# Transformer layer with causal attention and a quantised gated feed-forward block

A Trainium2 kernel in raw Bass, and a series of changes to it. Each change is traced through the code, then its result is given.

The attention phase runs 8 batches of 32 heads. For each head the tensor engine writes scores into one of two `ps_s` banks, the vector engine adds the mask and takes the row minimum (the query weights carry a negative scale), the scalar engine applies Exp, and the transposed probabilities are split into high and low halves for the product with `v_parts`. Projections of the next batch and the output projection of the previous one are placed between the heads by `FILL`, and many buffers are rings of two slots. The feed-forward phase rebuilds weights from codes with eight straight lines (the seven of `LINES` and the slope `LEFT_LAST`) joined by min and max, splits them into halves and runs gate, up and down matmuls over pairs of weight tiles. Inside each phase's block, the order between engines comes from semaphore counts that each engine's stream waits for.

## The inputs

The reference program's inputs, by name, type and shape:

~~~text
L0_attn_x: float32 [8, 256, 512]
L0_attn_Wq: float32 [512, 512]
L0_attn_bq: float32 [512]
L0_attn_Wk: float32 [512, 512]
L0_attn_bk: float32 [512]
L0_attn_Wv: float32 [512, 512]
L0_attn_bv: float32 [512]
L0_attn_Wo: float32 [512, 512]
L0_attn_bo: float32 [512]
L0_ffn_gate_q: int32 [1792, 512]
L0_ffn_gate_absmax: float32 [14336]
L0_ffn_up_q: int32 [1792, 512]
L0_ffn_up_absmax: float32 [14336]
L0_ffn_down_q: int32 [512, 1792]
L0_ffn_down_absmax: float32 [14336]
~~~

## The kernel

This version passes the check below. Parts that the changes do not touch are left out, as marked.

~~~python
from contextlib import ExitStack
import numpy as np
import concourse.bass as bass
from concourse import mybir
ALU = mybir.AluOpType
ACT = mybir.ActivationFunctionType
AX_X = mybir.AxisListType.X
F32 = mybir.dt.float32
F32R = mybir.dt.float32r
F16 = mybir.dt.float16
BF16 = mybir.dt.bfloat16
P = 128
B, L, D, H = 8, 256, 512, 32
HD = D // H
M = 1792
KT = D // P
QT = L // P
TILES = B * QT
PAIRS = H // 2
GROUPS = H // 4
CAUSAL = P + L
VW = 3 * HD + 1
VS = VW + 1
PSCALE = 2048.0
BIG = 1.0e30
EPS = 1e-5
MT = M // P
MPAIRS = MT // 2
CHUNK = 4 * P
CHUNKS = TILES // 4
UNITS = 6
LEFT = [(0.30380722880363464, 1.1266505718231201), (0.1301555633544922, 0.12570475041866302),
        (0.09966795146465302, 0.01456246618181467)]
LEFT_LAST = 0.09105003625154495
RIGHT = [(0.08134990185499191, -0.0017695986898615956), (0.0918029397726059, -0.0292965117841959),
         (0.12190717458724976, -0.16882602870464325), (0.2770431637763977, -1.2163453102111816)]
LINES = LEFT + RIGHT
ZERO_CODE = 7.0
FILL = {s: [] for s in range(H)}
for n, task in enumerate([("qk", 0, 2), ("qk", 1, 2), ("qk", 2, 2), ("qk", 3, 2), ("o", 0, 0), ("o", 0, 1),
                          ("qk", 4, 2), ("qk", 5, 2), ("o", 1, 0), ("o", 1, 1), ("qk", 6, 2), ("qk", 7, 2),
                          ("v", 0, 0), ("v", 0, 1), ("v", 1, 0), ("v", 1, 1)]):
    FILL[2 * n + 1].append(task)
FILL[4] += [("aT", 0, 2), ("aT", 1, 2)]
for g in range(PAIRS - 2):
    FILL[4 + 2 * g].append(("stack", g, 2))
FILL[31] += [("stack", PAIRS - 2, 2), ("stack", PAIRS - 1, 2)]
def tasks_of(first, last):
    steps, flat = {}, []
    for s in range(H):
        steps[s] = []
        for kind, n, half in FILL[s]:
            if (kind in ("aT", "o") and first) or (kind in ("qk", "stack", "v") and last):
                continue
            if half != 1:
                flat.append((kind, n))
            steps[s].append((kind, n, half, flat.index((kind, n))))
    return steps, flat
def attention_phase(nc, y, ident, x_t, x_tok, w_t, b_qk, b_v, b_o):
    with ExitStack() as ctx:
        def sb(name, shape, dt):
            return ctx.enter_context(nc.sbuf_tensor(name, shape, dt))
        def sem(name):
            return ctx.enter_context(nc.semaphore(name))
# ... lines 65 to 94 left out
        ps_s = [ctx.enter_context(nc.psum_tensor(f"ps_s{i}", [P, 512], F32)) for i in range(2)]
        ps_t = [ctx.enter_context(nc.psum_tensor(f"ps_t{i}", [P, 512], F32)) for i in range(2)]
        ps_o = [ctx.enter_context(nc.psum_tensor(f"ps_o{i}", [P, 512], F32)) for i in range(2)]
        ps_x = [ctx.enter_context(nc.psum_tensor(f"ps_x{i}", [P, 512], F32)) for i in range(2)]
# ... lines 99 to 120 left out
        def w_scale(w):
            return -1.0 / 4.0 if w == 0 else 1.0
        def evacuated(kind, n, b):
            return {"qk": (qk_lo_done, 8 * (b + 1) + n + 1), "stack": (stack_copied, 16 * (b + 1) + n + 1),
                    "v": (v_summed, 2 * (b + 1) + n + 1), "aT": (at_lo_done, 2 * (b - 1) + n + 1),
                    "o": (z_done, 2 * (b - 1) + n + 1)}[kind]
        START = [("qk", n) for n in range(4)]
        for f in range(KT):
            START += [("stack", g) for g in range(4 * f, 4 * f + 4)]
            START += [("qk", n) for n in (2 * f + 4, 2 * f + 5) if n < 2 * KT]
        START += [("v", t) for t in range(QT)]
        block = ctx.enter_context(nc.Block())
        @block.sync
        def _(sp):
            sp.dma_start(x_in[:], x_t[0]).then_inc(x_loaded, 16)
            for w in range(4):
                sp.dma_start(stage[:, w], w_t[w]).then_inc(w_loaded[w], 16)
                if w == 0:
                    sp.dma_start(bqk[:], b_qk).then_inc(b_loaded, 16)
                    sp.dma_start(bv[:], b_v.to_broadcast([P, D])).then_inc(b_loaded, 16)
                    sp.dma_start(bo[:], b_o.to_broadcast([P, D])).then_inc(b_loaded, 16)
            sp.wait_ge(x_lo_done, 1)
            sp.dma_start(x_in[:], x_t[1]).then_inc(x_loaded, 16)
            sp.wait_ge(w_lo_done, 4)
            sp.dma_start(y[:].rearrange("p (t n) -> p t n", t=TILES), x_tok).then_inc(tok_loaded, 16)
            with sp.Fori(2, B) as b:
                sp.wait_ge(x_lo_done, b)
                sp.dma_start(x_in[:], x_t[bass.ds(b, 1)].rearrange("a p k n -> p (a k) n")).then_inc(x_loaded, 16)
        @block.gpsimd
        def _(pool):
            nc.gpsimd.memset(sel[:].bitcast(F32), 0.0).then_inc(sel_zero, 1)
            nc.gpsimd.memset(ident[:], 0.0).then_inc(ident_zero, 1)
            nc.gpsimd.memset(mask[:], 0.0).then_inc(mask_zero, 1)
            for n, value in enumerate((EPS, -0.5, 1.5)):
                nc.gpsimd.memset(consts[:, n:n + 1], value).then_inc(consts_done, 1)
            pool.wait_ge(consts_done, 3)
            nc.gpsimd.memset(v_parts[:, :, :, :, 3 * HD:VW], 1.0).then_inc(ones_done, 1)
            pool.wait_ge(sel_zero, 1)
            for kind, copies in ((0, slice(0, 4, 2)), (1, slice(1, 4, 2)), (2, slice(0, 2)), (3, slice(2, 4))):
                for pair in range(4):
                    for c in range(4)[copies]:
# ... lines 162 to 165 left out
                        ).then_inc(sel_done, 1)
            pool.wait_ge(ident_zero, 1)
            nc.gpsimd.affine_select(out=ident[:], in_=ident[:], compare_op=ALU.not_equal, fill=1.0, base=0,
                                    pattern=[[-1, P]], channel_multiplier=1).then_inc(ident_done, 1)
            pool.wait_ge(mask_zero, 1)
            nc.gpsimd.affine_select(out=mask[:, P:L], in_=mask[:, P:L], compare_op=ALU.is_ge, fill=BIG, base=0,
                                    pattern=[[-1, P]], channel_multiplier=1).then_inc(mask_done, 1)
            pool.wait_ge(b_loaded, 48)
            def v_rest_step(b, par, t):
                if not (isinstance(b, int) and 2 * b + t == 0):
                    pool.wait_ge(v3_done, 2 * b + t)
                pool.wait_ge(v1_done, 2 * b + t + 1)
                nc.gpsimd.tensor_tensor(v_rest[:].rearrange("p (h d) -> p h d", h=H),
                                        v_sum[:].rearrange("p (h d) -> p h d", h=H),
                                        v_parts[:, par, t, :, 0:HD], ALU.subtract).then_inc(v_rest_done, 1)
                pool.wait_ge(v2_done, 2 * b + t + 1)
                nc.gpsimd.tensor_tensor(v_parts[:, par, t, :, 2 * HD:3 * HD],
                                        v_rest[:].rearrange("p (h d) -> p h d", h=H),
                                        v_parts[:, par, t, :, HD:2 * HD], ALU.subtract).then_inc(v3_done, 1)
            def normalise_heads(b, g):
                pool.wait_ge(o_sum_done, 8 * b + g + 1)
                out = att[:, :, 4 * g * HD:4 * (g + 1) * HD].rearrange("p t (h d) -> p t h d", h=4)
                inv = o_inv[:].rearrange("p (t h) -> p t h", t=QT).unsqueeze(3).to_broadcast([P, QT, 4, HD])
                nc.gpsimd.tensor_tensor(out, o_sum[:].rearrange("p (t h) d -> p t h d", t=QT), inv,
                                        ALU.mult).then_inc(att_done, 1)
            def add_bo(b):
                for t in range(QT):
                    cols = y[:, bass.ds((2 * b + t) * D, D)]
                    nc.gpsimd.tensor_tensor(cols, cols, bo[:], ALU.add).then_inc(bo_added, 1)
            def root(b, t):
                rstd_steps(nc, pool, moments, rs, consts, moments_done, 2 * b + t + 1, pool_step, RSTD_STEPS * (2 * b + t),
                           rs_done)
            def batch(b, par, first, last):
                for s in range(H):
                    if s == 0:
                        add_bo(b)
                    if s == 2 and not first:
                        normalise_heads(b - 1, GROUPS - 1)
                    if s >= 6 and s % 4 == 2:
                        normalise_heads(b, (s - 6) // 4)
                    if s == 13 and not first:
                        root(b - 1, 0)
                    if s == 21 and not first:
                        root(b - 1, 1)
                    if s in (27, 31) and not last:
                        v_rest_step(b + 1, 1 - par, (s - 27) // 4)
# ... lines 212 to 223 left out
        def _(act):
            def split_x(b):
                act.wait_ge(x_loaded, 16 * b + 16)
                if not (isinstance(b, int) and b == 0):
                    act.wait_ge(v_done, 2 * b)
                nc.scalar.activation(x_hi[:], x_in[:], ACT.Copy).then_inc(x_hi_done, 1)
            def evacuate(kind, n, bank, b, par):
                if kind == "qk":
                    f, w = n // 2, n % 2
                    act.wait_ge(qk_done, 8 * b + n + 1)
                    if not (isinstance(b, int) and b == 0 and f < 2):
                        act.wait_ge(stack_done, 16 * b + 4 * (f - 2) + 4)
                    nc.scalar.activation(qk_hi[:, f % 2, w], ps_x[bank][:, 0:L], ACT.Identity,
                                         bias=bqk[:, KT * w + f:KT * w + f + 1]).then_inc(qk_hi_done, 1)
                elif kind == "stack":
                    act.wait_ge(stack_done, 16 * b + n + 1)
                    nc.scalar.activation(stack[:, n], ps_x[bank][:], ACT.Copy).then_inc(stack_copied, 1)
                elif kind == "v":
                    act.wait_ge(v_summed, 2 * b + n + 1)
                    nc.scalar.activation(v_parts[:, par, n, :, 0:HD], v_sum[:].rearrange("p (h d) -> p h d", h=H),
                                         ACT.Copy).then_inc(v1_done, 1)
                elif kind == "aT":
                    act.wait_ge(at_done, 2 * b + n + 1)
                    nc.scalar.activation(at_hi[:, n], ps_x[bank][:], ACT.Copy).then_inc(at_hi_done, 1)
            def v2_step(b, par, t):
                act.wait_ge(v_rest_done, 2 * b + t + 1)
                nc.scalar.activation(v_parts[:, par, t, :, HD:2 * HD], v_rest[:].rearrange("p (h d) -> p h d", h=H),
                                     ACT.Copy).then_inc(v2_done, 1)
            def high_halves(head):
                act.wait_ge(pt_done, head + 1)
                if not (isinstance(head, int) and head < 2):
                    act.wait_ge(pv_done, head - 1)
                return nc.scalar.activation
            def batch(b, par, first, last):
                steps, flat = tasks_of(first, last)
                for s in range(H):
                    act.wait_ge(masked_done, 32 * b + s + 1)
                    if not (first and s < 2):
                        act.wait_ge(pt_done, 32 * b + s - 1)
                    for t, cols in ((0, slice(0, P)), (1, slice(P, CAUSAL))):
                        last_exp = nc.scalar.activation(probs[:, s % 2, cols], masked[:, s % 2, cols], ACT.Exp,
                                                        bias=low[:, s % 2, t:t + 1], scale=-1.0)
                    last_exp.then_inc(probs_done, 1)
                    if s == 0 and not last:
                        split_x(b + 1)
                    for kind, n, half_, k in steps[s]:
                        if half_:
                            evacuate(kind, n, k % 2, b - 1 if kind in ("aT", "o") else b + 1,
                                     1 - par)
                    if not (first and s == 0):
                        high_halves(32 * b + s - 1)(pt_hi[:, (s - 1) % 2], ps_t[(s - 1) % 2][:, 0:CAUSAL], ACT.Copy,
                                                    scale=PSCALE).then_inc(pt_hi_done, 1)
                    if s in (27, 31) and not last:
                        v2_step(b + 1, 1 - par, (s - 27) // 4)
            for w in range(4):
                act.wait_ge(w_loaded[w], 16)
                nc.scalar.activation(w_hi[:, w], stage[:, w], ACT.Copy, scale=w_scale(w)).then_inc(w_hi_done, 1)
                if w == 0:
                    split_x(0)
                    act.wait_ge(b_loaded, 48)
                    nc.scalar.activation(bqk[:, 0:KT], bqk[:, 0:KT], ACT.Copy, scale=w_scale(0)).then_inc(bq_done, 1)
            act.wait_ge(bq_done, 1)
            act.wait_ge(ones_done, 1)
# ... lines 287 to 294 left out
            batch(B - 1, 1, False, True)
            high_halves(32 * B - 1)(pt_hi[:, 1], ps_t[1][:, 0:CAUSAL], ACT.Copy, scale=PSCALE).then_inc(pt_hi_done, 1)
            for t in range(QT):
                evacuate("aT", t, t, B - 1, 0)
        @block.vector
        def _(dve):
            heads = dve.alloc_register("heads")
            dve.reg_mov(heads, 0)
            def split_x(b):
                dve.wait_ge(x_hi_done, b + 1)
                nc.vector.tensor_tensor(x_lo[:], x_in[:], x_hi[:].bitcast(F32), ALU.subtract).then_inc(x_lo_done, 1)
            def evacuate(kind, n, bank, b):
                if kind == "qk":
                    f, w = n // 2, n % 2
                    dve.wait_ge(qk_hi_done, 8 * b + n + 1)
                    nc.vector.scalar_tensor_tensor(
                        qk_lo[:, f % 2, w], ps_x[bank][:, 0:L], bqk[:, KT * w + f:KT * w + f + 1],
                        qk_hi[:, f % 2, w].bitcast(F32), ALU.add, ALU.subtract).then_inc(qk_lo_done, 1)
                elif kind == "v":
                    dve.wait_ge(v_done, 2 * b + n + 1)
                    if not (isinstance(b, int) and b == 0 and n == 0):
                        dve.wait_ge(v_rest_done, 2 * b + n)
                    nc.vector.tensor_tensor(v_sum[:], ps_x[bank][:], bv[:], ALU.add).then_inc(v_summed, 1)
                elif kind == "aT":
                    dve.wait_ge(at_hi_done, 2 * b + n + 1)
                    nc.vector.tensor_tensor(at_lo[:, n], ps_x[bank][:], at_hi[:, n].bitcast(F32),
                                            ALU.subtract).then_inc(at_lo_done, 1)
                elif kind == "o":
                    dve.wait_ge(o_done, 2 * b + n + 1)
                    dve.wait_ge(bo_added, 2 * b + n + 1)
                    cols = y[:, bass.ds((2 * b + n) * D, D)]
                    nc.vector.tensor_tensor(cols, ps_x[bank][:], cols, ALU.add).then_inc(z_done, 1)
            def layernorm(b, t, stage_):
                cols = y[:, bass.ds((2 * b + t) * D, D)]
                if stage_ == 0:
                    dve.wait_ge(tok_loaded, 16)
                    dve.wait_ge(z_done, 2 * b + t + 1)
                    nc.vector.bn_stats(stats[:], cols).then_inc(stats_done, 1)
                elif stage_ == 1:
                    dve.wait_ge(tok_loaded, 16)
                    dve.wait_ge(stats_done, 2 * b + t + 1)
                    nc.vector.bn_aggr(moments[:], stats[:]).then_inc(moments_done, 1)
                else:
                    dve.wait_ge(rs_done, 2 * b + t + 1)
                    nc.vector.tensor_scalar(cols, cols, moments[:, 0:1], rs[:, 3:4], ALU.subtract,
                                            ALU.mult).then_inc(x1_done, 1)
            def sum_heads(b, g):
# ... lines 342 to 346 left out
                nc.vector.tensor_reduce(o_sum[:], out[:, :, 0:3 * HD].rearrange("p h (c d) -> p h d c", c=3),
                                        axis=AX_X, op=ALU.add).then_inc(o_sum_done, 1)
            def low_halves(head, ring):
                dve.wait_ge(pt_hi_done, head + 1)
                nc.vector.scalar_tensor_tensor(pt_lo[:, ring], ps_t[ring][:, 0:CAUSAL], PSCALE, pt_hi[:, ring],
                                               ALU.mult, ALU.subtract).then_inc(pt_lo_done, 1)
            def batch(b, par, first, last):
                steps, flat = tasks_of(first, last)
                for s in range(H):
                    dve.reg_add(heads, heads, 1)
                    dve.wait_ge(mask_done, 1)
                    dve.wait_ge(scores_done, heads)
                    for t, cols, part in ((0, slice(0, P), slice(P, L)), (1, slice(P, CAUSAL), slice(0, L))):
                        last_min = nc.vector.tensor_tensor_reduce(
                            out=masked[:, s % 2, cols], in0=ps_s[s % 2][:, cols], in1=mask[:, part], scale=1.0,
                            scalar=3.0e38, op0=ALU.add, op1=ALU.min, accum_out=low[:, s % 2, t:t + 1])
                    last_min.then_inc(masked_done, 1)
                    if s == 0 and not last:
                        split_x(b + 1)
                    if s == 2 and not first:
                        sum_heads(b - 1, GROUPS - 1)
                    if s >= 6 and s % 4 == 2:
                        sum_heads(b, (s - 6) // 4)
                    for kind, n, half_, k in steps[s]:
                        if half_:
                            evacuate(kind, n, k % 2, b - 1 if kind in ("aT", "o") else b + 1)
                    if s in (12, 13, 15) and not first:
                        layernorm(b - 1, 0, {12: 0, 13: 1, 15: 2}[s])
                    if s in (20, 21, 23) and not first:
                        layernorm(b - 1, 1, {20: 0, 21: 1, 23: 2}[s])
                    if not (first and s == 0):
                        low_halves(32 * b + s - 1, (s - 1) % 2)
            for w in range(4):
                dve.wait_ge(w_hi_done, w + 1)
                nc.vector.scalar_tensor_tensor(
                    w_lo[:, w].rearrange("p k n -> p (k n)"), stage[:, w].rearrange("p k n -> p (k n)"), w_scale(w),
                    w_hi[:, w].rearrange("p k n -> p (k n)").bitcast(F32), ALU.mult, ALU.subtract,
                ).then_inc(w_lo_done, 1)
# ... lines 385 to 403 left out
        def _(pe):
# ... lines 405 to 409 left out
            def task(kind, n, half_, bank, b, b_of):
# ... lines 411 to 433 left out
                elif kind == "aT":
                    pe.wait_ge(att_done, 8 * b_of + 8)
                    for f in range(KT):
                        done = nc.tensor.transpose(out[:, f * P:(f + 1) * P], att[:, n, f * P:(f + 1) * P], ident[:])
                    done.then_inc(at_done, 1)
                elif kind == "o":
                    pe.wait_ge(at_lo_done, 2 * b_of + n + 1)
                    done = products(out[:], [(at_hi[:, n, f * P:(f + 1) * P], at_lo[:, n, f * P:(f + 1) * P],
                                              w_hi[:, 3, f], w_lo[:, 3, f]) for f in range(KT)], first, last)
                    if half_:
                        done.then_inc(o_done, 1)
            def transpose_probs(head, ring):
                pe.wait_ge(probs_done, head + 1)
                if not (isinstance(head, int) and head < 2):
                    pe.wait_ge(pt_lo_done, head - 1)
                for c in range(3):
                    done = nc.tensor.transpose(ps_t[ring][:, c * P:(c + 1) * P], probs[:, ring, c * P:(c + 1) * P],
                                               ident[:])
                done.then_inc(pt_done, 1)
            def values(b, par, h):
                ring, g, j = h % 2, h // 4, h % 4
                pe.wait_ge(pt_lo_done, 32 * b + h + 1)
                if h == 0:
                    pe.wait_ge(v3_done, 2 * b + 2)
                if j == 0 and not (isinstance(b, int) and b == 0 and g < 2):
                    pe.wait_ge(o_sum_done, 8 * b + g - 1)
                for t, blocks in ((0, ((0, 0),)), (1, ((1, 0), (2, 1)))):
                    out = ps_o[g % 2][:, (4 * t + j) * VS:(4 * t + j) * VS + VW]
                    todo = [(pt, c, k) for c, k in blocks for pt in (pt_hi, pt_lo)]
                    for n, (pt, c, k) in enumerate(todo):
                        done = nc.tensor.matmul(out, pt[:, ring, c * P:(c + 1) * P], v_parts[:, par, k, h],
                                                start=n == 0, stop=n == len(todo) - 1)
                done.then_inc(pv_done, 1)
            def batch(b, par, first, last):
                steps, flat = tasks_of(first, last)
                for s in range(H):
                    g, rows = s // 2, slice(64 * (s % 2), 64 * (s % 2) + 64)
                    if s % 2 == 0:
                        pe.wait_ge(stack_copied, 16 * b + g + 1)
                    if not (first and s < 2):
                        pe.wait_ge(masked_done, 32 * b + s - 1)
                    for t in range(QT):
                        done = nc.tensor.matmul(ps_s[s % 2][:, t * P:t * P + (t + 1) * P],
                                                stack[rows, g, t * P:(t + 1) * P],
                                                stack[rows, g, L:L + (t + 1) * P], start=True, stop=True)
                    done.then_inc(scores_done, 1)
                    for kind, n, half_, k in steps[s]:
                        if half_ != 1:
                            if k >= 2:
                                pe.wait_ge(*evacuated(*flat[k - 2], b))
                            else:
                                pe.wait_ge(*last_evacuated(b, k, first))
                        task(kind, n, half_, k % 2, b, b - 1 if kind in ("aT", "o") else b + 1)
                    if not (first and s == 0):
                        transpose_probs(32 * b + s - 1, (s - 1) % 2)
                    if not (first and s < 2):
                        if s < 2:
                            values(b - 1, 1 - par, H - 2 + s)
                        else:
                            values(b, par, s - 2)
            def last_evacuated(b, k, first):
                kind, n = (START if first else tasks_of(False, False)[1])[-2:][k]
                return evacuated(kind, n, b - 1)
            pe.wait_ge(sel_done, 32)
            pe.wait_ge(ident_done, 1)
            pe.wait_ge(w_lo_done, 2)
            for k, (kind, n) in enumerate(START):
                if kind == "v" and n == 0:
                    pe.wait_ge(w_lo_done, 4)
                if k >= 2:
                    pe.wait_ge(*evacuated(*START[k - 2], -1))
                task(kind, n, 2, k % 2, -1, 0)
            batch(0, 0, True, False)
# ... lines 507 to 513 left out
            for t in range(QT):
                pe.wait_ge(z_done, 2 * (B - 2) + t + 1)
                task("aT", t, 2, t, B, B - 1)
            for t in range(QT):
                pe.wait_ge(at_lo_done, 2 * (B - 1) + t + 1)
                task("o", t, 2, t, B, B - 1)
def rstd_steps(nc, pool, moments, rs, consts, ready, count, steps, steps_before, done):
    pool.wait_ge(ready, count)
    nc.gpsimd.tensor_tensor(rs[:, 0:1], moments[:, 1:2], consts[:, 0:1], ALU.add).then_inc(steps, 1)
    pool.wait_ge(steps, steps_before + 1)
    nc.gpsimd.tensor_tensor(rs[:, 1:2], rs[:, 0:1], consts[:, 1:2], ALU.pow).then_inc(steps, 1)
# ... lines 525 to 534 left out
RSTD_STEPS = 6
def ffn_phase(nc, y, ident, gate_q, up_q, down_q, gate_a, up_a, down_a, out):
    with ExitStack() as ctx:
        def sb(name, shape, dt):
            return ctx.enter_context(nc.sbuf_tensor(name, shape, dt))
        def sem(name):
            return ctx.enter_context(nc.semaphore(name))
# ... lines 542 to 560 left out
        ps_g = [ctx.enter_context(nc.psum_tensor(f"ps_g{i}", [P, 512], F32)) for i in range(2)]
        ps_u = [ctx.enter_context(nc.psum_tensor(f"ps_u{i}", [P, 512], F32)) for i in range(2)]
        ps_y = [ctx.enter_context(nc.psum_tensor(f"ps_y{i}", [P, 512], F32)) for i in range(4)]
# ... lines 564 to 572 left out
            sem("f_stats_done"), sem("f_moments_done"), sem("f_rs_done"), sem("f_pool_step"), sem("norm_done"),
            sem("stored"))
        DEQ = 8
        L1, R1, L2, R2, L3, R3, CODE, SCALED = range(DEQ)
        def unit(u):
            return u // 3, u % 3
        def weights_by(slot):
            return 54 * slot // 8
        def lines_by(slot):
            done = weights_by(slot)
            return done // 9 * 9 + (8 if done % 9 else 0)
        block = ctx.enter_context(nc.Block())
        @block.sync
        def _(sp):
            def load(pair, u, first):
                tile, matrix = unit(u)
                if not (first and u < 2):
                    sp.wait_ge(z_done, 6 * pair + u - 1)
                    sp.wait_ge(deq, DEQ * (6 * pair + u - 2) + SCALED + 1)
                q = (gate_q, up_q, down_q)[matrix]
                a = (gate_a, up_a, down_a)[matrix]
                j = 2 * pair + tile
                sp.dma_start(codes[:, u % 2], q[bass.ds(j, 1)].rearrange("a p n -> (a p) n")).then_inc(loaded[u % 2], 16)
                for side in range(2):
                    row = a[bass.ds(j, 1), side, :].to_broadcast([64, D])
                    sp.dma_start(scales[64 * side:64 * side + 64, u % 2], row).then_inc(loaded[u % 2], 16)
            for u in range(UNITS):
                load(0, u, True)
            with sp.Fori(1, MPAIRS) as pair:
                for u in range(UNITS):
                    load(pair, u, False)
            for t in range(TILES):
                sp.wait_ge(norm_done, t + 1)
                sp.dma_start(out[t], y[:, t * D:(t + 1) * D]).then_inc(stored, 16)
            sp.wait_ge(stored, 16 * TILES)
        @block.gpsimd
        def _(pool):
            for n, value in enumerate((EPS, -0.5, 1.5)):
                nc.gpsimd.memset(consts[:, n:n + 1], value).then_inc(consts_done, 1)
            pool.wait_ge(consts_done, 3)
            for t in range(TILES):
                if t:
                    pool.wait_ge(norm_done, t)
                rstd_steps(nc, pool, moments, rs, consts, moments_done, t + 1, pool_step, RSTD_STEPS * t, rs_done)
        @block.scalar
        def _(act):
            def dequant(pair, par, k, first):
                u, n = k // 9, k % 9
                tile, matrix = unit(u)
                count = 6 * pair + u
                if n == 0:
                    act.wait_ge(loaded[u % 2], 48 * (3 * pair + u // 2 + 1))
                    if not (first and u < 2):
                        act.wait_ge(deq, DEQ * (count - 2) + L3 + 1)
                    nc.scalar.activation(z[:, u % 2], codes[:, u % 2], ACT.Copy, bias=-ZERO_CODE).then_inc(z_done, 1)
                elif n < 8:
                    if n == 1:
                        act.wait_ge(z_done, count + 1)
                    if not (first and u == 0):
                        reader = (L1, L1, L2, R1, R1, R2, R3)[n - 1]
                        act.wait_ge(deq, DEQ * (count - 1) + reader + 1)
                    slope, at_zero = LINES[n - 1]
                    nc.scalar.activation(lines[:, n - 1], z[:, u % 2], ACT.Copy, scale=slope, bias=at_zero
                                         ).then_inc(line_done, 1)
                else:
                    act.wait_ge(deq, DEQ * count + SCALED + 1)
                    if not (isinstance(pair, int) and pair < 2):
                        if matrix < 2:
                            act.wait_ge(up_done, 8 * (pair - 1))
                        else:
                            act.wait_ge(down_done, 16 * (pair - 1))
                    nc.scalar.activation(wt_hi[:, par, tile, matrix], w[:, u % 2], ACT.Copy).then_inc(w_hi_done, 1)
            def hidden(step, par, tile, first):
                count = 2 * step + tile
                act.wait_ge(gate_done, count + 1)
                if not (first and step == 0):
                    act.wait_ge(hid_done, count - 1)
                nc.scalar.activation(silu_g[:, tile], ps_g[tile][:], ACT.Silu).then_inc(silu_done, 1)
            def high_half(step, par, tile, first):
                count = 2 * step + tile
                act.wait_ge(hid_done, count + 1)
                if not (first and step < 2):
                    act.wait_ge(down_done, 4 * (step - 1))
                nc.scalar.activation(h_hi[:, par, tile], hid[:, tile], ACT.Copy).then_inc(h_hi_done, 1)
            def pair_steps(pair, par, first, last):
                for c in range(CHUNKS):
                    step = 4 * pair + c
                    for tile in range(2):
                        if not last:
                            for k in range(lines_by(2 * c + tile), lines_by(2 * c + tile + 1)):
                                dequant(pair + 1, 1 - par, k, False)
                        hidden(step, c % 2, tile, first)
                        high_half(step, c % 2, tile, first)
            for k in range(54):
                dequant(0, 0, k, True)
            for n in range(KT * CHUNKS):
                act.wait_ge(xt_done, n + 1)
                nc.scalar.activation(xt_hi[:, n % KT, (n // KT) * CHUNK:(n // KT + 1) * CHUNK], ps_y[n % 4][:],
                                     ACT.Copy).then_inc(xt_hi_done, 1)
            pair_steps(0, 0, True, False)
            with act.Fori(0, (MPAIRS - 3) // 2) as i:
                pair_steps(2 * i + 1, 1, False, False)
                pair_steps(2 * i + 2, 0, False, False)
            pair_steps(MPAIRS - 2, 1, False, False)
            pair_steps(MPAIRS - 1, 0, False, True)
        @block.vector
        def _(dve):
            def dequant(pair, par, k, first):
                u, n = k // 9, k % 9
                tile, matrix = unit(u)
                count = 6 * pair + u
                before = DEQ * count
                ready = 7 * count
                if n == L1:
                    dve.wait_ge(line_done, ready + 2)
                    nc.vector.tensor_tensor(left[:], lines[:, 0], lines[:, 1], ALU.min).then_inc(deq, 1)
                elif n == R1:
                    dve.wait_ge(line_done, ready + 5)
                    nc.vector.scalar_tensor_tensor(right[:], lines[:, 3], 0.0, lines[:, 4], ALU.max,
                                                   ALU.max).then_inc(deq, 1)
                elif n == L2:
                    dve.wait_ge(deq, before + L1 + 1)
                    nc.vector.tensor_tensor(left[:], left[:], lines[:, 2], ALU.min).then_inc(deq, 1)
                elif n == R2:
                    dve.wait_ge(line_done, ready + 6)
                    dve.wait_ge(deq, before + R1 + 1)
                    nc.vector.tensor_tensor(right[:], right[:], lines[:, 5], ALU.max).then_inc(deq, 1)
                elif n == L3:
                    dve.wait_ge(deq, before + L2 + 1)
                    nc.vector.scalar_tensor_tensor(left[:], z[:, u % 2], LEFT_LAST, left[:], ALU.mult,
                                                   ALU.min).then_inc(deq, 1)
                elif n == R3:
                    dve.wait_ge(line_done, ready + 7)
                    dve.wait_ge(deq, before + R2 + 1)
                    nc.vector.tensor_tensor(right[:], right[:], lines[:, 6], ALU.max).then_inc(deq, 1)
                elif n == CODE:
                    dve.wait_ge(deq, before + R3 + 1)
                    if not (first and u < 2):
                        dve.wait_ge(w_lo_done, count - 1)
                    nc.vector.scalar_tensor_tensor(w[:, u % 2], left[:], 0.0, right[:], ALU.min,
                                                   ALU.add).then_inc(deq, 1)
                elif n == SCALED:
                    dve.wait_ge(deq, before + CODE + 1)
                    dve.wait_ge(loaded[u % 2], 48 * (3 * pair + u // 2 + 1))
                    nc.vector.tensor_tensor(w[:, u % 2], w[:, u % 2], scales[:, u % 2], ALU.mult).then_inc(deq, 1)
                else:
                    dve.wait_ge(w_hi_done, count + 1)
                    nc.vector.tensor_tensor(wt_lo[:, par, tile, matrix], w[:, u % 2],
                                            wt_hi[:, par, tile, matrix].bitcast(F32), ALU.subtract
                                            ).then_inc(w_lo_done, 1)
            def hidden(step, par, tile, first):
                count = 2 * step + tile
                dve.wait_ge(up_done, count + 1)
                dve.wait_ge(silu_done, count + 1)
                if not (first and step == 0):
                    dve.wait_ge(h_lo_done, count - 1)
                nc.vector.tensor_tensor(hid[:, tile], ps_u[tile][:], silu_g[:, tile], ALU.mult).then_inc(hid_done, 1)
            def low_half(step, par, tile):
                dve.wait_ge(h_hi_done, 2 * step + tile + 1)
                nc.vector.tensor_tensor(h_lo[:, par, tile], hid[:, tile], h_hi[:, par, tile].bitcast(F32),
                                        ALU.subtract).then_inc(h_lo_done, 1)
            def add(step, c):
                for r in range(4):
                    cols = y[:, (4 * c + r) * D:(4 * c + r + 1) * D]
                    dve.wait_ge(down_done, 4 * step + r + 1)
                    nc.vector.tensor_tensor(cols, ps_y[r][:], cols, ALU.add).then_inc(added, 1)
            def normalise(c):
                for t in range(4 * c, 4 * c + 4):
                    cols = y[:, t * D:(t + 1) * D]
                    dve.wait_ge(added, 4 * (4 * (MPAIRS - 1)) + t + 1)
                    nc.vector.bn_stats(stats[:, t % 2], cols).then_inc(stats_done, 1)
                    dve.wait_ge(stats_done, t + 1)
# ... lines 745 to 748 left out
            def pair_steps(pair, par, first, last):
                for c in range(CHUNKS):
                    step = 4 * pair + c
                    if not (first and c < 2):
                        add(step - 2, (c - 2) % 4)
                    if last and c >= 2:
                        normalise(c - 2)
                    for tile in range(2):
                        if not last:
                            for k in range(weights_by(2 * c + tile), weights_by(2 * c + tile + 1)):
                                dequant(pair + 1, 1 - par, k, False)
                        hidden(step, c % 2, tile, first)
                        low_half(step, c % 2, tile)
            for k in range(54):
                dequant(0, 0, k, True)
            for n in range(KT * CHUNKS):
# ... lines 765 to 778 left out
        def _(pe):
            def gate_up(step, par, tile, c, first):
                count = 2 * step + tile
                if not (first and step == 0):
                    pe.wait_ge(hid_done, count - 1)
                cols = slice(c * CHUNK, (c + 1) * CHUNK)
                for matrix, bank, done_sem in ((0, ps_g[tile], gate_done), (1, ps_u[tile], up_done)):
                    n = 0
                    for k in range(KT):
                        hi = wt_hi[:, par, tile, matrix, k * P:(k + 1) * P]
                        lo = wt_lo[:, par, tile, matrix, k * P:(k + 1) * P]
                        for s, m in ((hi, xt_hi), (hi, xt_lo), (lo, xt_hi)):
                            done = nc.tensor.matmul(bank[:], s, m[:, k, cols], start=n == 0, stop=n == 3 * KT - 1)
                            n += 1
                    done.then_inc(done_sem, 1)
            def down(step, par, w_par, first):
                pe.wait_ge(h_lo_done, 2 * step + 2)
                for r in range(4):
                    if first:
                        pe.wait_ge(xt_lo_done, KT * CHUNKS)
                    else:
                        pe.wait_ge(added, 4 * (step - 1) + r + 1)
                    rows = slice(r * P, (r + 1) * P)
                    n = 0
                    for tile in range(2):
                        w_hi, w_lo = wt_hi[:, w_par, tile, 2], wt_lo[:, w_par, tile, 2]
                        for s, m in ((h_hi, w_hi), (h_hi, w_lo), (h_lo, w_hi)):
                            done = nc.tensor.matmul(ps_y[r][:], s[:, par, tile, rows], m, start=n == 0, stop=n == 5)
                            n += 1
                    done.then_inc(down_done, 1)
            def pair_steps(pair, par, first, last):
                pe.wait_ge(w_lo_done, 6 * pair + 6)
                for c in range(CHUNKS):
                    step = 4 * pair + c
                    for tile in range(2):
                        gate_up(step, par, tile, c, first)
                    if not (first and c == 0):
                        down(step - 1, (c - 1) % 2, par if c else 1 - par, first and c == 1)
            for n in range(KT * CHUNKS):
                f, c = n % KT, n // KT
                if n >= 4:
                    pe.wait_ge(xt_lo_done, n - 3)
                for r in range(4):
                    t = 4 * c + r
                    done = nc.tensor.transpose(ps_y[n % 4][:, r * P:(r + 1) * P],
                                               y[:, t * D + f * P:t * D + (f + 1) * P], ident[:])
                done.then_inc(xt_done, 1)
            pe.wait_ge(xt_lo_done, KT * CHUNKS)
            pair_steps(0, 0, True, False)
            with pe.Fori(0, (MPAIRS - 3) // 2) as i:
                pair_steps(2 * i + 1, 1, False, False)
                pair_steps(2 * i + 2, 0, False, False)
            pair_steps(MPAIRS - 2, 1, False, False)
            pair_steps(MPAIRS - 1, 0, False, True)
            down(4 * MPAIRS - 1, 1, 0, False)
def build(nc, x_t, x_tok, w_t, b_qk, b_v, b_o, gate_q, up_q, down_q, gate_a, up_a, down_a, out):
    with nc.sbuf_tensor("y", [P, TILES * D], F32) as y, nc.sbuf_tensor("ident", [P, P], F32) as ident:
        attention_phase(nc, y, ident, x_t, x_tok, w_t, b_qk, b_v, b_o)
        ffn_phase(nc, y, ident, gate_q, up_q, down_q, gate_a, up_a, down_a, out)
def kernel(L0_attn_x, L0_attn_Wq, L0_attn_bq, L0_attn_Wk, L0_attn_bk, L0_attn_Wv, L0_attn_bv, L0_attn_Wo, L0_attn_bo,
# ... lines 839 to 841 left out
    def features(w):
        return np.asarray(w).T.reshape(KT, P, D).transpose(1, 0, 2)
    def hidden_q(q):
        return np.asarray(q).reshape(MT, P, KT, P).transpose(0, 3, 2, 1).reshape(MT, P, D)
# ... lines 846 to 864 left out
    args = [nc.dram_tensor(name, a.shape, mybir.dt.from_np(a.dtype), kind="ExternalInput").ap()
            for name, a in arrays.items()]
    out = nc.dram_tensor("out", (TILES, P, D), F32, kind="ExternalOutput").ap()
# ... lines 868 to 871 left out
~~~

## The check

Each version is built for the chip and then run in the instruction-level simulator with its race detector on. The run must end, and the outputs must be finite and agree with the reference within bounds. A version can fail by a data race (a PSUM bank conflict among them), a semaphore race, a deadlock, NaN or inf, wrong values, a read of memory that it has not written, or a refusal by the build. The simulator fills memory that was never written with NaN and refuses most reads of bytes that still belong to an earlier tile.

## Change 1, to the kernel above

~~~diff
--- before.py
+++ after.py
@@ -298,8 +298,6 @@
                 evacuate("aT", t, t, B - 1, 0)
         @block.vector
         def _(dve):
-            heads = dve.alloc_register("heads")
-            dve.reg_mov(heads, 0)
             def split_x(b):
                 dve.wait_ge(x_hi_done, b + 1)
                 nc.vector.tensor_tensor(x_lo[:], x_in[:], x_hi[:].bitcast(F32), ALU.subtract).then_inc(x_lo_done, 1)
@@ -353,9 +351,10 @@
             def batch(b, par, first, last):
                 steps, flat = tasks_of(first, last)
                 for s in range(H):
-                    dve.reg_add(heads, heads, 1)
                     dve.wait_ge(mask_done, 1)
-                    dve.wait_ge(scores_done, heads)
+                    dve.wait_ge(scores_done, 32 * b + s + 1)
+                    if not (first and s < 2):
+                        dve.wait_ge(probs_done, 32 * b + s - 1)
                     for t, cols, part in ((0, slice(0, P), slice(P, L)), (1, slice(P, CAUSAL), slice(0, L))):
                         last_min = nc.vector.tensor_tensor_reduce(
                             out=masked[:, s % 2, cols], in0=ps_s[s % 2][:, cols], in1=mask[:, part], scale=1.0,
@@ -466,6 +465,7 @@
                 done.then_inc(pv_done, 1)
             def batch(b, par, first, last):
                 steps, flat = tasks_of(first, last)
+                before = START if first else tasks_of(False, False)[1] if not (isinstance(b, int) and b == 1) else None
                 for s in range(H):
                     g, rows = s // 2, slice(64 * (s % 2), 64 * (s % 2) + 64)
                     if s % 2 == 0:
~~~

The vector engine's `heads` register gives way to the expression `32 * b + s + 1` in its `scores_done` wait, a `probs_done` wait is added before `masked` is rewritten, and the tensor engine's `batch` gains an unused `before`. Two things are to be checked: whether the new `scores_done` target equals the old running count in every batch, and whether the `probs_done` target can always be reached.

The register starts at 0 with `dve.reg_mov(heads, 0)`, and each of the 32 passes of a batch adds 1 before its wait. At the wait that follows b batches and s earlier heads it holds 32·b + s + 1. The new target `32 * b + s + 1` uses the same b from which `low_halves(32 * b + s - 1, (s - 1) % 2)` forms its head number. Head 0 of batch 1 waits for 33 either way, so the targets agree.

Write h for 32·b + s. The new wait asks for `probs_done` at h - 1, the Exp of head h - 2. Ahead of it in the vector engine's stream stands `low_halves` of head h - 2, which waits `pt_hi_done` at h - 1. `high_halves` of that head waits `pt_done` at h - 1, and its `transpose_probs` waits `probs_done` at h - 1.

The count is therefore present when the vector engine arrives, and `first and s < 2` skips heads 0 and 1, which have no head h - 2. `before` is a Python value that issues no instruction, so every wait can be met.

Verdict: it passes the check.

Result: the version passed the check.

## Change 2, to the kernel above

~~~diff
--- before.py
+++ after.py
@@ -40,11 +40,10 @@
 for n, task in enumerate([("qk", 0, 2), ("qk", 1, 2), ("qk", 2, 2), ("qk", 3, 2), ("o", 0, 0), ("o", 0, 1),
                           ("qk", 4, 2), ("qk", 5, 2), ("o", 1, 0), ("o", 1, 1), ("qk", 6, 2), ("qk", 7, 2),
                           ("v", 0, 0), ("v", 0, 1), ("v", 1, 0), ("v", 1, 1)]):
-    FILL[2 * n + 1].append(task)
+    FILL[min(2 * n + 1, 30)].append(task)
 FILL[4] += [("aT", 0, 2), ("aT", 1, 2)]
-for g in range(PAIRS - 2):
-    FILL[4 + 2 * g].append(("stack", g, 2))
-FILL[31] += [("stack", PAIRS - 2, 2), ("stack", PAIRS - 1, 2)]
+for g in range(PAIRS):
+    FILL[4 + 2 * g if g < PAIRS - 3 else 31].append(("stack", g, 2))
 def tasks_of(first, last):
     steps, flat = {}, []
     for s in range(H):
@@ -264,15 +263,15 @@
                         last_exp = nc.scalar.activation(probs[:, s % 2, cols], masked[:, s % 2, cols], ACT.Exp,
                                                         bias=low[:, s % 2, t:t + 1], scale=-1.0)
                     last_exp.then_inc(probs_done, 1)
+                    if not (first and s == 0):
+                        high_halves(32 * b + s - 1)(pt_hi[:, (s - 1) % 2], ps_t[(s - 1) % 2][:, 0:CAUSAL], ACT.Copy,
+                                                    scale=PSCALE).then_inc(pt_hi_done, 1)
                     if s == 0 and not last:
                         split_x(b + 1)
                     for kind, n, half_, k in steps[s]:
                         if half_:
                             evacuate(kind, n, k % 2, b - 1 if kind in ("aT", "o") else b + 1,
                                      1 - par)
-                    if not (first and s == 0):
-                        high_halves(32 * b + s - 1)(pt_hi[:, (s - 1) % 2], ps_t[(s - 1) % 2][:, 0:CAUSAL], ACT.Copy,
-                                                    scale=PSCALE).then_inc(pt_hi_done, 1)
                     if s in (27, 31) and not last:
                         v2_step(b + 1, 1 - par, (s - 27) // 4)
             for w in range(4):
@@ -361,6 +360,8 @@
                             out=masked[:, s % 2, cols], in0=ps_s[s % 2][:, cols], in1=mask[:, part], scale=1.0,
                             scalar=3.0e38, op0=ALU.add, op1=ALU.min, accum_out=low[:, s % 2, t:t + 1])
                     last_min.then_inc(masked_done, 1)
+                    if not (first and s == 0):
+                        low_halves(32 * b + s - 1, (s - 1) % 2)
                     if s == 0 and not last:
                         split_x(b + 1)
                     if s == 2 and not first:
@@ -374,8 +375,6 @@
                         layernorm(b - 1, 0, {12: 0, 13: 1, 15: 2}[s])
                     if s in (20, 21, 23) and not first:
                         layernorm(b - 1, 1, {20: 0, 21: 1, 23: 2}[s])
-                    if not (first and s == 0):
-                        low_halves(32 * b + s - 1, (s - 1) % 2)
             for w in range(4):
                 dve.wait_ge(w_hi_done, w + 1)
                 nc.vector.scalar_tensor_tensor(
@@ -464,6 +463,14 @@
                         done = nc.tensor.matmul(out, pt[:, ring, c * P:(c + 1) * P], v_parts[:, par, k, h],
                                                 start=n == 0, stop=n == len(todo) - 1)
                 done.then_inc(pv_done, 1)
+            def fill(tasks, flat, b, first):
+                for kind, n, half_, k in tasks:
+                    if half_ != 1:
+                        if k >= 2:
+                            pe.wait_ge(*evacuated(*flat[k - 2], b))
+                        else:
+                            pe.wait_ge(*last_evacuated(b, k, first))
+                    task(kind, n, half_, k % 2, b, b - 1 if kind in ("aT", "o") else b + 1)
             def batch(b, par, first, last):
                 steps, flat = tasks_of(first, last)
                 for s in range(H):
@@ -491,6 +498,7 @@
                             values(b - 1, 1 - par, H - 2 + s)
                         else:
                             values(b, par, s - 2)
+                    fill(steps[s][2:], flat, b, first)
             def last_evacuated(b, k, first):
                 kind, n = (START if first else tasks_of(False, False)[1])[-2:][k]
                 return evacuated(kind, n, b - 1)
~~~

The change shifts late `FILL` tasks, moves `high_halves` and `low_halves` ahead of the evacuations, and adds a `fill` call over `steps[s][2:]` after `values`. Two things are to be checked: whether the tensor engine issues each task of `steps[s]` exactly once, and whether it reaches `transpose_probs` without waiting for an evacuation now placed behind `high_halves` or `low_halves` of that head.

The new `fill(steps[s][2:], flat, b, first)` follows `values`, while the loop `for kind, n, half_, k in steps[s]:` ahead of `transpose_probs` still covers the whole list. A third task of a step is therefore issued twice. Step 31 now holds stacks 13, 14 and 15, so stack 15 is repeated. In batch 0 every other step has at most one task, because `aT` is dropped.

In step 31 of batch 0 the first loop issues stacks 13 and 14. Before stack 15, `flat[k - 2]` is stack 13, so the tensor engine waits `stack_copied` at 16 + 13 + 1 = 30. The 16 stacks of `START` and stacks 0 to 12 give 29.

The scalar engine's copy of stack 13 now stands behind `high_halves` of head 30, which waits `pt_done` at 31. That increment belongs to `transpose_probs` of head 30, behind the tensor engine's own wait. `low_halves` of head 30 waits `pt_hi_done` at 31. The circle is closed, and the repeated stack 15 lies later in the step, unreached.

Verdict: it deadlocks.

Result: the version deadlocked.

~~~text
DeadlockException: Deadlock detected!
simulate(): machine quiescent with 7 timeline(s) still parked — deadlock:
  Core 0: ACT waits for PE, PE waits for ACT.
  The program has branches, so an instruction said to be still to come may never run.
  Core 0: ACT is stuck at I-924 (EventSemaphore, just before kernel.py:267): pt_done (Sem134) is 30 and must be >= 31. PE I-4479 (Matmult, kernel.py:449) would add 1, but comes 8 instructions after I-4470, where PE is stuck; 97 more instructions would add to it.
  Core 0: PE is stuck at I-4470 (EventSemaphore, just before kernel.py:423): stack_copied (Sem124) is 29 and must be >= 30. ACT I-927 (Activation, kernel.py:239) would add 1, but comes 2 instructions after I-924, where ACT is stuck; 34 more instructions would add to it.
[cut]
~~~

## Change 3, to the kernel above

This one passes the check and is taken as given; later changes start from it.

~~~diff
--- before.py
+++ after.py
@@ -755,7 +755,8 @@
                         normalise(c - 2)
                     for tile in range(2):
                         if not last:
-                            for k in range(weights_by(2 * c + tile), weights_by(2 * c + tile + 1)):
+                            a, z_ = 54 * (2 * c + tile) // 8, 54 * (2 * c + tile + 1) // 8
+                            for k in range(a, z_):
                                 dequant(pair + 1, 1 - par, k, False)
                         hidden(step, c % 2, tile, first)
                         low_half(step, c % 2, tile)
~~~

## Change 4, on top of change 3

~~~diff
--- before.py
+++ after.py
@@ -35,7 +35,6 @@
 RIGHT = [(0.08134990185499191, -0.0017695986898615956), (0.0918029397726059, -0.0292965117841959),
          (0.12190717458724976, -0.16882602870464325), (0.2770431637763977, -1.2163453102111816)]
 LINES = LEFT + RIGHT
-ZERO_CODE = 7.0
 FILL = {s: [] for s in range(H)}
 for n, task in enumerate([("qk", 0, 2), ("qk", 1, 2), ("qk", 2, 2), ("qk", 3, 2), ("o", 0, 0), ("o", 0, 1),
                           ("qk", 4, 2), ("qk", 5, 2), ("o", 1, 0), ("o", 1, 1), ("qk", 6, 2), ("qk", 7, 2),
@@ -124,11 +123,7 @@
             return {"qk": (qk_lo_done, 8 * (b + 1) + n + 1), "stack": (stack_copied, 16 * (b + 1) + n + 1),
                     "v": (v_summed, 2 * (b + 1) + n + 1), "aT": (at_lo_done, 2 * (b - 1) + n + 1),
                     "o": (z_done, 2 * (b - 1) + n + 1)}[kind]
-        START = [("qk", n) for n in range(4)]
-        for f in range(KT):
-            START += [("stack", g) for g in range(4 * f, 4 * f + 4)]
-            START += [("qk", n) for n in (2 * f + 4, 2 * f + 5) if n < 2 * KT]
-        START += [("v", t) for t in range(QT)]
+        START = [("qk", n) for n in range(8)] + [("stack", g) for g in range(PAIRS)] + [("v", t) for t in range(QT)]
         block = ctx.enter_context(nc.Block())
         @block.sync
         def _(sp):
@@ -172,8 +167,6 @@
                                     pattern=[[-1, P]], channel_multiplier=1).then_inc(mask_done, 1)
             pool.wait_ge(b_loaded, 48)
             def v_rest_step(b, par, t):
-                if not (isinstance(b, int) and 2 * b + t == 0):
-                    pool.wait_ge(v3_done, 2 * b + t)
                 pool.wait_ge(v1_done, 2 * b + t + 1)
                 nc.gpsimd.tensor_tensor(v_rest[:].rearrange("p (h d) -> p h d", h=H),
                                         v_sum[:].rearrange("p (h d) -> p h d", h=H),
@@ -466,6 +459,7 @@
                 done.then_inc(pv_done, 1)
             def batch(b, par, first, last):
                 steps, flat = tasks_of(first, last)
+                before = START if first else tasks_of(False, False)[1] if not (isinstance(b, int) and b == 1) else None
                 for s in range(H):
                     g, rows = s // 2, slice(64 * (s % 2), 64 * (s % 2) + 64)
                     if s % 2 == 0:
@@ -576,11 +570,6 @@
         L1, R1, L2, R2, L3, R3, CODE, SCALED = range(DEQ)
         def unit(u):
             return u // 3, u % 3
-        def weights_by(slot):
-            return 54 * slot // 8
-        def lines_by(slot):
-            done = weights_by(slot)
-            return done // 9 * 9 + (8 if done % 9 else 0)
         block = ctx.enter_context(nc.Block())
         @block.sync
         def _(sp):
@@ -607,9 +596,20 @@
             sp.wait_ge(stored, 16 * TILES)
         @block.gpsimd
         def _(pool):
+            def centre(pair, u, first):
+                pool.wait_ge(loaded[u % 2], 48 * (3 * pair + u // 2 + 1))
+                if not (first and u < 2):
+                    pool.wait_ge(deq, DEQ * (6 * pair + u - 2) + L3 + 1)
+                    pool.wait_ge(line_done, 7 * (6 * pair + u - 1))
+                nc.gpsimd.tensor_scalar(z[:, u % 2], codes[:, u % 2], -7.0, None, ALU.add).then_inc(z_done, 1)
             for n, value in enumerate((EPS, -0.5, 1.5)):
                 nc.gpsimd.memset(consts[:, n:n + 1], value).then_inc(consts_done, 1)
             pool.wait_ge(consts_done, 3)
+            for u in range(UNITS):
+                centre(0, u, True)
+            with pool.Fori(1, MPAIRS) as pair:
+                for u in range(UNITS):
+                    centre(pair, u, False)
             for t in range(TILES):
                 if t:
                     pool.wait_ge(norm_done, t)
@@ -617,30 +617,20 @@
         @block.scalar
         def _(act):
             def dequant(pair, par, k, first):
-                u, n = k // 9, k % 9
+                u, n = k // 8, k % 8
                 tile, matrix = unit(u)
                 count = 6 * pair + u
-                if n == 0:
-                    act.wait_ge(loaded[u % 2], 48 * (3 * pair + u // 2 + 1))
-                    if not (first and u < 2):
-                        act.wait_ge(deq, DEQ * (count - 2) + L3 + 1)
-                    nc.scalar.activation(z[:, u % 2], codes[:, u % 2], ACT.Copy, bias=-ZERO_CODE).then_inc(z_done, 1)
-                elif n < 8:
-                    if n == 1:
+                if n < 7:
+                    if n == 0:
                         act.wait_ge(z_done, count + 1)
                     if not (first and u == 0):
-                        reader = (L1, L1, L2, R1, R1, R2, R3)[n - 1]
+                        reader = (L1, L1, L2, R1, R1, R2, R3)[n]
                         act.wait_ge(deq, DEQ * (count - 1) + reader + 1)
-                    slope, at_zero = LINES[n - 1]
-                    nc.scalar.activation(lines[:, n - 1], z[:, u % 2], ACT.Copy, scale=slope, bias=at_zero
+                    slope, at_zero = LINES[n]
+                    nc.scalar.activation(lines[:, n], z[:, u % 2], ACT.Copy, scale=slope, bias=at_zero
                                          ).then_inc(line_done, 1)
                 else:
                     act.wait_ge(deq, DEQ * count + SCALED + 1)
-                    if not (isinstance(pair, int) and pair < 2):
-                        if matrix < 2:
-                            act.wait_ge(up_done, 8 * (pair - 1))
-                        else:
-                            act.wait_ge(down_done, 16 * (pair - 1))
                     nc.scalar.activation(wt_hi[:, par, tile, matrix], w[:, u % 2], ACT.Copy).then_inc(w_hi_done, 1)
             def hidden(step, par, tile, first):
                 count = 2 * step + tile
@@ -659,11 +649,13 @@
                     step = 4 * pair + c
                     for tile in range(2):
                         if not last:
-                            for k in range(lines_by(2 * c + tile), lines_by(2 * c + tile + 1)):
+                            if c == 0 and tile == 0 and not first:
+                                act.wait_ge(down_done, 16 * pair)
+                            for k in range(6 * (2 * c + tile), 6 * (2 * c + tile + 1)):
                                 dequant(pair + 1, 1 - par, k, False)
                         hidden(step, c % 2, tile, first)
                         high_half(step, c % 2, tile, first)
-            for k in range(54):
+            for k in range(48):
                 dequant(0, 0, k, True)
             for n in range(KT * CHUNKS):
                 act.wait_ge(xt_done, n + 1)
~~~

The change puts all `qk` tasks first in `START`, drops a `v3_done` wait, moves centring of `codes` to GpSimd's `centre`, and regroups the scalar engine's `dequant` into six items per slot. Two things are to be checked: whether each `stack_done` wait in `evacuate` can be met under the new `START`, and whether each slot's `line_done` targets are reached before the scalar engine needs that slot's `hid_done`.

For b = 0, `evacuate` lets a `qk` item with f = n // 2 of at least 2 wait `stack_done` at 4 * (f - 2) + 4, so `qk` 4 needs 4. The new `START` puts `qk` 0 to 7 at positions 0 to 7 and stacks 0 to 3 at 8 to 11. The tensor engine issues positions 0 to 5. At position 6, `evacuated(*START[k - 2], -1)` names `qk` 4, so it waits `qk_lo_done` at 5. The vector engine waits `qk_hi_done` at 5, and the scalar engine waits `stack_done` at 4 with the count at 0. The stacks stand behind position 6: a deadlock.

At the second place, pair 0 has 42 lines, and slot 0 issues items 0 to 5 for pair 1, reaching 48. The scalar engine then waits `hid_done` in `high_half`, while the vector engine's `R3` waits `line_done` at 49 ahead of `hidden`. This is another deadlock.

Without the `v3_done` wait, GpSimd's rewrite of `v_rest` for t = 1 follows its own read for t = 0 by instruction order alone. That place and the second deadlock both lie behind the stall in `START`.

Verdict: it deadlocks.

Result: the version deadlocked.

~~~text
DeadlockException: Deadlock detected!
simulate(): machine quiescent with 23 timeline(s) still parked — deadlock:
  core 0 I-12201: parked on SemWait { wait: SyncWait { sync_type: semaphore, id: 119, ant_name: Some("x_lo_done"), wait_mode: sem_ge_reg, wait_value: None, wait_reg: Some("SP_SP___fori_64_i_snap_67") }, receive_overhead_ns: 0 }
  core 0 I-195: parked on SemWait { wait: SyncWait { sync_type: semaphore, id: 127, ant_name: Some("v1_done"), wait_mode: sem_ge_imm, wait_value: Some(1), wait_reg: None }, receive_overhead_ns: 35 }
  core 0 I-197: parked on DeviceAcquire { device: Engine { engine: Pool, component: WAIT_STAGE }, role: OTHER, parts: DeviceParts { mask: 65535, mode: 0 } }
  core 0 I-199: parked on DeviceAcquire { device: Engine { engine: Pool, component: WAIT_STAGE }, role: OTHER, parts: DeviceParts { mask: 65535, mode: 0 } }
[cut]
~~~
